# A change to a kernel

A Trainium2 kernel in raw Bass. Each change is traced through the code before it is run; then its result is given, and at the end why.

## The inputs

From the reference program:

~~~python
kernel_name = 'mk_adj_resnorm_d4_adj_r2_53b48c'
~~~

The reference program's inputs, by name, type and shape:

~~~text
x: float32 [8, 1024, 128]
adj: int32 [1024, 1024]
L0_gnn_W: float32 [8, 128, 16]
L0_gnn_a_src: float32 [8, 16]
L0_gnn_a_dst: float32 [8, 16]
L0_gnn_beta_tilde: float32 []
L0_gnn_W_out: float32 [128, 128]
L1_gnn_W: float32 [128, 128]
L1_gnn_a: float32 [256, 1]
L2_gnn_Wq: float32 [128, 128]
L2_gnn_bq: float32 [128]
L2_gnn_Wk: float32 [128, 128]
L2_gnn_bk: float32 [128]
L2_gnn_Wv: float32 [128, 128]
L2_gnn_bv: float32 [128]
L2_gnn_Wo: float32 [128, 128]
L2_gnn_bo: float32 [128]
L2_gnn_gamma: float32 [128]
L2_gnn_beta: float32 [128]
L3_gnn_wq: float32 [128, 128]
L3_gnn_bq: float32 [128]
L3_gnn_wk: float32 [128, 128]
L3_gnn_bk: float32 [128]
L3_gnn_wv: float32 [128, 128]
L3_gnn_bv: float32 [128]
L3_gnn_wo: float32 [128, 128]
L3_gnn_bo: float32 [128]
~~~

## The kernel

This version passes the check below. Parts that the changes do not touch are left out, as marked.

~~~python
import math
from contextlib import ExitStack
import concourse.bass as bass
from concourse import mybir
F32 = mybir.dt.float32
F16 = mybir.dt.float16
BF16 = mybir.dt.bfloat16
F8 = mybir.dt.float8e4
I32 = mybir.dt.int32
ALU = mybir.AluOpType
ACT = mybir.ActivationFunctionType
AX = mybir.AxisListType
P = 128
NT = 8
N = NT * P
HALF = 512
EPS_LN = 1e-5
EPS_LOG = 1e-6
FAR = 1e30
LOWEST_MAX = -6e4
DEN_FLOOR = 2.0 ** -60
SLOPE = (0.2, 0.01)
LAM = (1.0 - SLOPE[0], 1.0 - SLOPE[1])
TAU_START = 80.0
CLIP = 10.0
HD = 32
ROWS = 3 * HD
EXP_LN_SET = 6
G_TILES = 8
RHOS = 5
EDGES = 3
X_OF = {0: 0, 5: 0, 1: 1, 3: 1, 2: 2, 4: 2}
SLOT = 230.0
SIGNAL = 0.12
PSUM_USES = ("ut", "ht", "wout", "tops", "tbc", "val", "xt", "bc", "val1", "e1t", "q", "k", "v", "mx", "mt", "sc", "out")
WORK = {
    "pe": dict(tops=1.8, tbc=0.15, val=1.9, gmm=1.8, ut=1.9, ht=1.9, wout=1.9, xt=1.9, bc=1.8, val1=1.2, e1t=1.8, q=1.8, k=1.8,
               v=1.9, mx=0.48, mt=0.2, sc=0.92, den=0.9, av=0.95, out=1.9, l1mm=2.2),
    "act": dict(relu=1.25, gev=1.07, gev1=1.07, htc=1.07, rowc=1.07, rowx=1.35, wg=0.5, rs=0.55, xtc=1.07, rho1=1.4, wg1=0.45,
                hi=1.15, mrw=0.25, ex=1.04, rc=1.4),
    "dve": dict(mul=1.33, hn=1.2, xadd=1.25, xadd1=1.1, stat=3.7, gam=3.6, norm=1.7, top=1.4, tau=0.9, nk=0.1, dm=0.14, vp=0.95,
                top1=1.4, dm1=0.1, vm1=0.75, l1=2.3, lo=1.3, vb=1.25, mxr=1.25, mu=0.72, absn=0.8),
    "pool": dict(clip=1.1, ad=1.4, res=2.6),
    "sp": dict(gx=0.5, rowd=0.5, rho=0.5, edge=0.5, adjn=0.5, absd=0.5, abl=0.5, ld=0.5, st=0.5, stack=1.0, mrd=0.5),
}
LANDING = dict(gx=3.0, rowd=2.5, rho=5.0, edge=3.5, adjn=4.0, absd=3.0, abl=3.0, ld=5.0, st=3.5, stack=7.0, mrd=2.5)
class Sequences:
    def __init__(self, B):
        slots = range(B + 4)
        self.units, self.tiles, self.row_uses, self.u0, self.sums = [], [], [], [], []
        self.lds, self.xts, self.stacks, self.edges, self.absents = {0: [], 1: [], 2: []}, [], [], [], []
        for n in slots:
            for layer, b in ((2, n - 2), (3, n - 3)):
                if 0 <= b < B:
                    self.units += [(layer, b, i) for i in range(2 * NT)]
            one = 0 <= n - 1 < B
            if one:
                self.u0.append((("htc", n - 1), ("wout", n - 1)))
            for g in range(2):
                if n < B:
                    self.tiles += [(("relu", n, g, jt, q), ("gmm", n, g, jt)) for jt in range(NT) for q in range(4)]
                    self.row_uses += [(("rho", n, 4 * g + q), ("relu", n, g, NT - 1, q)) for q in range(4)]
                    self.edges += [(n, g, jt) for jt in range(NT)]
                    self.u0.append((("gev", n, g), ("ut", n, g)))
                    self.sums.append(("gev", n, g))
                if g == 0 and one:
                    self.tiles += [(("l1", n - 1, u), ("l1mm", n - 1, u | 1)) for u in range(8)]
                    self.row_uses.append((("rho1", n - 1), ("l1", n - 1, 7)))
                    for half in range(2):
                        self.u0.append((("gev1", n - 1, half), ("e1t", n - 1, half)))
                        self.sums.append(("gev1", n - 1, half))
            for i, s, b in ((0, 0, n - 1), (1, 1, n - 1), (2, 2, n - 2), (0, 5, n - 2), (1, 3, n - 3)):
                if 0 <= b < B:
                    self.lds[i].append(("ld", b, s))
            for layer, b in ((3, n - 3), (1, n - 1), (2, n - 1)):
                if 0 <= b < B:
                    self.xts.append((layer, b))
                    if layer > 1:
                        self.stacks.append((layer, b))
            if 0 <= n - 3 < B:
                self.absents += [(n - 3, it) for it in range(NT)]
        self.unit_no = {u: m for m, u in enumerate(self.units)}
        self.tile_no = {t: i for i, (t, _) in enumerate(self.tiles)}
        self.row_no = {t: i for i, (t, _) in enumerate(self.row_uses)}
    def tile_freed_by(self, stage):
        i = self.tile_no[stage]
        return self.tiles[i - G_TILES][1] if i >= G_TILES else None
    def row_freed_by(self, stage):
        i = self.row_no[stage]
        return self.row_uses[i - RHOS][1] if i >= RHOS else None
    def u0_freed_by(self, stage):
        i = [w for w, _ in self.u0].index(stage)
        return self.u0[i - 1][1] if i else None
    def sums_freed_by(self, stage):
        i = self.sums.index(stage)
        return self.sums[i - 1] if i else None
    def x_freed_by(self, stage):
        seq = self.lds[X_OF[stage[2]]]
        i = seq.index(stage)
        if not i:
            return []
        _, b, s = seq[i - 1]
        return {0: [("st", b, 0), ("xt", 1, b)], 1: [("st", b, 1), ("xt", 2, b)], 2: [("st", b, 4), ("xt", 3, b)],
                5: [("gam", b)], 3: [("st", b, 3)]}[s]
    def xT_freed_by(self, layer, b):
        i = self.xts.index((layer, b))
        if not i:
            return []
        layer, b = self.xts[i - 1]
        if layer == 1:
            return [("bc", b, 0), ("bc", b, 1), ("val1", b, 0), ("val1", b, 1)]
        return [("q", layer, b), ("k", layer, b), ("v", layer, b)]
    def parts_before(self, layer, b):
        i = self.stacks.index((layer, b))
        return self.stacks[i - 1] if i else None
    def edge_before(self, key):
        i = self.edges.index(key)
        return self.edges[i - EDGES] if i >= EDGES else None
    def absent_before(self, key):
        i = self.absents.index(key)
        return self.absents[i - 2] if i >= 2 else None
    def drained_before(self, unit):
        for layer, b, i in reversed(self.units[:self.unit_no[unit]]):
            if layer == 2:
                return layer, b, i
            if i % NT == NT - 1:
                return layer, b, i // NT
        return None
    def chunk_freed_by(self, b, i):
        for layer, b1, i1 in reversed(self.units[:self.unit_no[2, b, i]]):
            if layer == 2 and i1 % NT and i1 % 2 == i % 2:
                return "ad", b1, i1
        return None
def stages(B, seq):
    due, after, uses = {}, {}, {}
    def step(t, stage, *inputs):
        due[stage] = t
        after[stage] = [s for s in inputs if s is not None]
    def use(t, stage, freed_by, *inputs):
        step(t, stage, *inputs)
        uses[stage] = freed_by
    def when(cond, *stage):
        return stage if cond else None
    def layer_norm(t, b, s, added, *inputs):
        step(t, ("stat", b, s), added)
        step(t + 4.0, ("rs", b, s), ("stat", b, s))
        if s == 2:
            step(t + 5.0, ("gam", b), ("rs", b, s), *inputs)
        else:
            step(t + 5.0, ("norm", b, s), ("rs", b, s))
    def project(t, layer, b):
        x = ("xtc", layer, b)
        use(t, ("xt", layer, b), x, ("norm", b, 4 if layer == 3 else layer - 1))
        step(t + 2.0, x, ("xt", layer, b), *seq.xT_freed_by(layer, b))
        if layer == 1:
            use(t + 4.0, ("bc", b, 0), ("top1", b, 0), x)
            use(t + 6.0, ("bc", b, 1), ("rho1", b), x)
            step(t + 6.0, ("top1", b, 0), ("bc", b, 0), when(b, "dm1", b - 1, 1))
            step(t + 7.0, ("top1", b, 1), ("bc", b, 1), ("top1", b, 0))
            step(t + 8.0, ("rho1", b), ("top1", b, 1), seq.row_freed_by(("rho1", b)), when(b, "l1", b - 1, 7))
            for half in range(2):
                t1 = t + 9.0 + 4.0 * half
                use(t1, ("val1", b, half), ("vm1", b, half), x)
                step(t1 + 1.0, ("dm1", b, half), ("val1", b, half), ("top1", b, 0))
                step(t1 + 2.0, ("wg1", b, half), ("dm1", b, half), when(b, "l1mm", b - 1, 7))
                step(t1 + 3.0, ("vm1", b, half), ("wg1", b, half), when(b >= 3, "out", 3, b - 3))
            return
        older = seq.parts_before(layer, b)
        for i, m in enumerate("qk"):
            t1 = t + 4.0 + 4.0 * i
            use(t1, (m, layer, b), ("lo", layer, b, i), x)
            step(t1 + 1.0, ("hi", layer, b, i), (m, layer, b), when(older, "stack", *(older or ()), i))
            step(t1 + 2.0, ("lo", layer, b, i), ("hi", layer, b, i))
            step(t1 + 3.0, ("stack", layer, b, i), ("lo", layer, b, i),
                 *(("sc", layer, b - 1, 2 * NT - 1, p) for p in range(2) if b))
        use(t + 12.0, ("v", layer, b), ("vb", layer, b), x)
        step(t + 13.0, ("vb", layer, b), ("v", layer, b), when(b, "av", layer, b - 1, 2 * NT - 1))
    def main_unit(t, layer, b, i):
        m = seq.unit_no[layer, b, i]
        old = seq.drained_before((layer, b, i))
        half, jt = i // NT, i % NT
        for p in range(2):
            use(t + p, ("sc", layer, b, i, p), ("ex", layer, b, i, p), ("stack", layer, b, 0), ("stack", layer, b, 1),
                when(layer == 3, "mrd", b))
            step(t + 1.2 + p, ("ex", layer, b, i, p), ("sc", layer, b, i, p),
                 ("av", *seq.units[m - 2]) if m >= 2 else ("absn", NT - 1))
        if layer == 2:
            for p in range(2):
                step(t + 2.4 + p, ("clip", b, i, p), ("ex", 2, b, i, p))
            step(t + 4.6, ("den", b, i), ("clip", b, i, 0), ("clip", b, i, 1), when(old, "rc", *(old or ())))
            step(t + 5.6, ("av", 2, b, i), ("den", b, i), ("vb", 2, b), when(old, "mu", *(old or ())))
            step(t + 5.6, ("rc", 2, b, i), ("den", b, i))
            step(t + 7.0, ("mu", 2, b, i), ("rc", 2, b, i), ("av", 2, b, i), when(b and i == 0, "out", 2, b - 1),
                 seq.chunk_freed_by(b, i) if jt else None)
            if jt:
                step(t + 8.0, ("ad", b, i), ("mu", 2, b, i), ("ad", b, i - 1) if jt > 1 else ("mu", 2, b, i - 1))
        else:
            first = jt == 0 and old
            step(t + 4.0, ("av", 3, b, i), ("ex", 3, b, i, 0), ("ex", 3, b, i, 1), ("vb", 3, b),
                 when(jt, "av", 3, b, i - 1), when(first, "rc", *(old or ())), when(first, "mu", *(old or ())))
            if jt == NT - 1:
                step(t + 6.0, ("rc", 3, b, half), ("av", 3, b, i))
                step(t + 7.0, ("mu", 3, b, half), ("rc", 3, b, half), when(half == 0 and b + 2 < B, "l1mm", b + 2, 7),
                     when(half == 0 and b, "out", 3, b - 1))
    def gat_due(n, g, jt, q):
        return n * SLOT + (2.0 + 12.0 * jt + 3.0 * q if g == 0 else 127.0 + 12.0 * jt + 3.0 * q)
    for b in range(B):
        t = b * SLOT - 90.0
        step(t, ("gx", b), when(b, "tops", b - 1), when(b, "val", b - 1, 0), when(b, "val", b - 1, 1))
        use(t + 10.0, ("tops", b), ("rowc", b), ("gx", b))
        step(t + 11.0, ("top", b), ("tops", b), when(b, "tbc", b - 1))
        step(t + 12.0, ("rowc", b), ("top", b), when(b, "rowd", b - 1))
        use(t + 12.0, ("tbc", b), ("tau", b), ("top", b))
        step(t + 13.0, ("tau", b), ("tbc", b), when(b, "rowx", b - 1), when(b >= 2, "dm", b - 2, 1))
        step(t + 14.0, ("rowx", b), ("tau", b), ("rowc", b), when(b >= 2, "mul", b - 2, 1, NT - 1, 3))
        step(t + 15.0, ("nk", b), ("rowx", b))
        step(t + 15.0, ("rowd", b), ("rowx", b), when(b >= 2, "rho", b - 2, 7))
        for g in range(2):
            t = b * SLOT - 65.0 if g == 0 else b * SLOT + 45.0
            use(t, ("val", b, g), ("vp", b, g), ("gx", b))
            step(t + 1.0, ("dm", b, g), ("val", b, g), ("tau", b), ("wg", b, 0) if g else when(b, "wg", b - 1, 1))
            step(t + 1.5, ("wg", b, g), ("dm", b, g), ("vp", b, 0) if g else when(b, "vp", b - 1, 1),
                 when(b >= 2, "relu", b - 2, g, NT - 1, 3))
            step(t + 2.0, ("vp", b, g), ("wg", b, g), when(b, "gmm", b - 1, g, NT - 1))
            for q in range(4):
                stage = ("rho", b, 4 * g + q)
                step(gat_due(b, g, 0, q) - 8.0, stage, ("rowd", b), seq.row_freed_by(stage))
            for jt in range(NT):
                t = gat_due(b, g, jt, 0)
                older = seq.edge_before((b, g, jt))
                step(t - 8.0, ("edge", b, g, jt), when(older, "mul", *(older or ()), 3), when(not b, "rho", 0, 3))
                for q in range(4):
                    stage = ("relu", b, g, jt, q)
                    older = (jt, q - 1) if q else (jt - 1, 3)
                    step(t + 3.0 * q, stage, ("rho", b, 4 * g + q), ("nk", b), ("wg", b, g), seq.tile_freed_by(stage),
                         when(older > (0, -1), "relu", b, g, *older))
                    step(t + 3.0 * q + 1.5, ("mul", b, g, jt, q), stage, ("edge", b, g, jt),
                         when(older > (0, -1), "mul", b, g, *older))
                step(t + 12.0, ("gmm", b, g, jt), ("mul", b, g, jt, 3), ("vp", b, g),
                     ("gmm", b, g, jt - 1) if jt else seq.sums_freed_by(("gev", b, g)))
            step(t + 14.0, ("gev", b, g), ("gmm", b, g, NT - 1), seq.u0_freed_by(("gev", b, g)))
            use(t + 15.0, ("ut", b, g), ("hn", b, g), ("gev", b, g))
            step(t + 17.0, ("hn", b, g), ("ut", b, g), when(b and g == 0, "ht", b - 1))
        t0 = (b + 1) * SLOT
        step(t0 - 15.0, ("ld", b, 0), *seq.x_freed_by(("ld", b, 0)))
        use(t0 + 2.0, ("ht", b), ("htc", b), ("hn", b, 0), ("hn", b, 1))
        step(t0 + 3.0, ("htc", b), ("ht", b), seq.u0_freed_by(("htc", b)))
        use(t0 + 4.0, ("wout", b), ("xadd", b, 0), ("htc", b))
        step(t0 + 6.0, ("xadd", b, 0), ("wout", b), ("ld", b, 0))
        layer_norm(t0 + 7.0, b, 0, ("xadd", b, 0))
        step(t0 + 13.0, ("st", b, 0), ("norm", b, 0))
        project(t0 + 14.0, 1, b)
        step(t0 + 60.0, ("ld", b, 1), ("st", b, 0), *seq.x_freed_by(("ld", b, 1)))
        for u in range(8):
            t, half = t0 + 100.0 + 2.5 * u + 3.0 * (u // 4), u // 4
            step(t, ("l1", b, u), ("rho1", b), ("wg1", b, 0), ("wg1", b, 1), seq.tile_freed_by(("l1", b, u)),
                 when(u, "l1", b, u - 1))
            step(t + 2.0, ("l1mm", b, u), ("l1", b, u), ("vm1", b, 0), ("vm1", b, 1), when(u, "l1mm", b, u - 1),
                 seq.sums_freed_by(("gev1", b, half)) if u % 4 == 0 else None)
            if u % 4 == 3:
                step(t + 4.0, ("gev1", b, half), ("l1mm", b, u), seq.u0_freed_by(("gev1", b, half)))
                use(t + 5.0, ("e1t", b, half), ("xadd1", b, half), ("gev1", b, half))
                step(t + 7.0, ("xadd1", b, half), ("e1t", b, half), ("ld", b, 1), when(half, "xadd1", b, 0))
        layer_norm(t0 + 130.0, b, 1, ("xadd1", b, 1))
        step(t0 + 136.0, ("st", b, 1), ("norm", b, 1))
        project(t0 + 137.0, 2, b)
        t0 = (b + 2) * SLOT
        for i in range(2 * NT):
            main_unit(t0 + 4.0 + 7.0 * i, 2, b, i)
        step(t0 + 55.0, ("ld", b, 2), ("st", b, 1), *seq.x_freed_by(("ld", b, 2)))
        step(t0 + 56.0, ("ld", b, 5), ("st", b, 1), *seq.x_freed_by(("ld", b, 5)))
        step(t0 + 90.0, ("res", b, 2), ("ld", b, 2))
        step(t0 + 90.0, ("res", b, 5), ("ld", b, 5))
        t = t0 + 120.0
        use(t, ("out", 2, b), ("xadd", b, 2), ("ad", b, NT - 1), ("ad", b, 2 * NT - 1))
        step(t + 2.0, ("xadd", b, 2), ("out", 2, b), ("res", b, 2))
        layer_norm(t + 3.0, b, 2, ("xadd", b, 2), ("res", b, 5))
        layer_norm(t + 12.0, b, 4, ("gam", b))
        step(t + 20.0, ("st", b, 4), ("norm", b, 4))
        t0 = (b + 3) * SLOT
        project(t0 + 0.5, 3, b)
        for it in range(NT):
            older = seq.absent_before((b, it))
            step(t0 + 10.0 + 11.2 * (it - 1.5), ("abl", b, it), *(("absd", i) for i in range(NT)),
                 *(("mxr", *older, h) for h in range(4) if older))
            for h in range(4):
                t = t0 + 20.0 + 2.8 * (4 * it + h)
                use(t, ("mx", b, it, h), ("mxr", b, it, h), ("stack", 3, b, 0), ("stack", 3, b, 1))
                step(t + 0.6, ("mxr", b, it, h), ("mx", b, it, h), ("abl", b, it), when(b, "mt", b - 1))
        use(t0 + 111.0, ("mt", b), ("mrw", b), *(("mxr", b, it, h) for it in range(NT) for h in range(4)))
        step(t0 + 111.5, ("mrw", b), ("mt", b), when(b, "mrd", b - 1))
        step(t0 + 112.0, ("mrd", b), ("mrw", b), *(("sc", 3, b - 1, 2 * NT - 1, p) for p in range(2) if b))
        for i in range(2 * NT):
            main_unit(t0 + 118.0 + 6.5 * i, 3, b, i)
        step(t0 + 185.0, ("ld", b, 3), ("st", b, 4), *seq.x_freed_by(("ld", b, 3)))
        step(t0 + 195.0, ("res", b, 3), ("ld", b, 3))
        t = t0 + 225.0
        use(t, ("out", 3, b), ("xadd", b, 3), ("mu", 3, b, 0), ("mu", 3, b, 1))
        step(t + 1.0, ("xadd", b, 3), ("out", 3, b), ("res", b, 3))
        layer_norm(t + 2.0, b, 3, ("xadd", b, 3))
        step(t + 8.0, ("st", b, 3), ("norm", b, 3))
    for it in range(NT):
        step(10.0 + 12.0 * it, ("adjn", it), ("mul", 0, 0, 0, 0), when(it >= 2, "absn", it - 2))
        step(20.0 + 12.0 * it, ("absn", it), ("adjn", it), when(it >= 2, "absd", it - 2))
        step(22.0 + 12.0 * it, ("absd", it), ("absn", it))
    return in_turn(due, after, uses)
def in_turn(due, after, uses):
    engine_of = {name: engine for engine, names in WORK.items() for name in names}
    missing, followers, known = {}, {s: [] for s in due}, dict.fromkeys(due, 0.0)
    for stage, inputs in after.items():
        missing[stage] = len(inputs)
        for s in inputs:
            followers[s].append(stage)
    frees = {by: stage for stage, by in uses.items()}
    ready = {e: [] for e in WORK}
    for stage, count in missing.items():
        if not count:
            ready[engine_of[stage[0]]].append((due[stage], 0.0, stage))
    order, idle_at, free_at, half_of = {e: [] for e in WORK}, dict.fromkeys(WORK, 0.0), [0.0, 0.0], {}
    now, left = 0.0, len(due)
    while left:
        events = []
        for e in WORK:
            if idle_at[e] > now:
                events.append(idle_at[e])
                continue
            best = None
            for entry in ready[e]:
                t, known_at, stage = entry
                if known_at > now:
                    events.append(known_at)
                elif stage in uses and min(free_at) > now:
                    if min(free_at) < 1e9:
                        events.append(min(free_at))
                elif best is None or entry < best:
                    best = entry
            if best is None:
                continue
            ready[e].remove(best)
            stage = best[2]
            order[e].append(stage)
            left -= 1
            idle_at[e] = now + WORK[e][stage[0]]
            events.append(idle_at[e])
            done = idle_at[e] + LANDING.get(stage[0], SIGNAL)
            if stage in uses:
                half_of[stage] = free_at.index(min(free_at))
                free_at[half_of[stage]] = 1e9
            if stage in frees:
                free_at[half_of[frees[stage]]] = done
            for s in followers[stage]:
                known[s] = max(known[s], idle_at[e] if engine_of[s[0]] == e and e != "sp" else done)
                missing[s] -= 1
                if not missing[s]:
                    ready[engine_of[s[0]]].append((due[s], known[s], s))
        assert events or not left, "the plan cannot go on"
        if events:
            now = min(events)
    return order, half_of
def numbered(order):
    nth, count = {}, {}
    for engine in order.values():
        for stage in engine:
            count[stage[0]] = count.get(stage[0], 0) + 1
            nth[stage] = count[stage[0]]
    return nth
def build(nc, x, xT_in, adj, adjT, w0, a0s, a0d, beta0, wo0, w1, a1, w2, b2, gamma2, beta2, w3, b3, out):
    B = x.shape[0]
    seq = Sequences(B)
    order, half_of = stages(B, seq)
    nth = numbered(order)
    QSCALE = float(HD) ** -0.5
    W, BIAS = {2: w2, 3: w3}, {2: b2, 3: b3}
    psum_use, half_use, halves = {}, {}, [0, 0]
    for s in order["pe"]:
        if s[0] in PSUM_USES:
            psum_use[s] = len(psum_use) + 1
            halves[half_of[s]] += 1
            half_use[s] = halves[half_of[s]]
    sums_use = {s: i + 1 for i, s in enumerate(s for s in order["pe"] if s[0] in ("gmm", "l1mm"))}
    sums_out = {s: i + 1 for i, s in enumerate(seq.sums)}
    parts = {s: i + 1 for i, s in enumerate(seq.stacks)}
    edge_no = {s: i for i, s in enumerate(seq.edges)}
    absent_no = {s: i for i, s in enumerate(seq.absents)}
    rho_load, loads = {}, [0] * RHOS
    for i, (s, _) in enumerate(seq.row_uses):
        if s[0] == "rho":
            loads[i % RHOS] += 1
            rho_load[s] = loads[i % RHOS]
    ld_count, st_count, sts = {s: i + 1 for q in seq.lds.values() for i, s in enumerate(q)}, {}, [0] * 3
    for s in order["sp"]:
        if s[0] == "st":
            sts[X_OF[s[2]]] += 1
            st_count[s] = sts[X_OF[s[2]]]
    last_max = {b: [s for s in order["dve"] if s[:2] == ("mxr", b)][-1] for b in range(B)}
    ctx = ExitStack()
    with ctx:
        def sb(name, shape, dt=F32):
            return ctx.enter_context(nc.sbuf_tensor(name, shape, dt))
        def ps(name, shape):
            return ctx.enter_context(nc.psum_tensor(name, shape, F32))
        def sem(name):
            return ctx.enter_context(nc.semaphore(name))
        def scratch(name, shape, dt=F32):
            return nc.dram_tensor(name, shape, dt, kind="Internal").ap()
        xs_d = scratch("xs_d", [B, N, P])
        edge_d = scratch("edge_d", [NT, P, N])
        absent_d = scratch("absent_d", [NT, P, N], BF16)
        rows_d = scratch("rows_d", [2, 8, N])
        parts_d = scratch("parts_d", [2, 2, 2, 4, HD, N], F16)
        absent = sb("absent", [P, NT, N], F8)
        edges = sb("edges", [P, EDGES, N])
        ring = sb("ring", [P, G_TILES, N])
        rho = sb("rho", [P, RHOS, N])
        pair = sb("pair", [P, 4, N])
        absrow = sb("absrow", [P, 2, N], BF16)
        xb = [sb(f"xb{i}", [P, NT, P]) for i in range(3)]
        xT = sb("xT", [P, N])
        gxT = sb("gxT", [P, N])
        U0 = sb("U0", [P, N])
        H = sb("H", [P, NT, P])
        U2 = sb("U2", [P, N])
        U3 = sb("U3", [P, N])
        qs = {l: sb(f"qs{l}", [P, 4, N], F16) for l in (2, 3)}
        ks = {l: sb(f"ks{l}", [P, 4, N], F16) for l in (2, 3)}
        vals = {l: sb(f"vals{l}", [P, NT, P]) for l in (2, 3)}
        vp = [sb(f"vp{g}", [P, NT, 4, 17]) for g in range(2)]
        hilo = sb("hilo", [P, 2, 2, N], F16)
        rows = sb("rows", [8, N])
        chunk = sb("chunk", [P, 2, HALF])
        rden = sb("rden", [P, 2, HALF])
        den_log = sb("den_log", [P, HALF])
        identf = sb("identf", [P, P])
        identb = sb("identb", [P, P], BF16)
        ones = sb("ones", [P, P])
        selD = sb("selD", [P, 1])
        consts = sb("consts", [P, 4])
        wcat0 = sb("wcat0", [P, 2, 68])
        wcat1 = sb("wcat1", [P, 129])
        wsd0 = sb("wsd0", [P, 16])
        wsd1 = sb("wsd1", [P, 2])
        wout0 = sb("wout0", [P, P])
        wt = {(l, n): sb(f"w{n}{l}", [P, P]) for l in (2, 3) for n in "qkvo"}
        bcol = {(l, n): sb(f"b{n}{l}", [P, 1]) for l in (2, 3) for n in "qk"}
        bvB = {l: sb(f"bv{l}", [P, P]) for l in (2, 3)}
        boB = {l: sb(f"bo{l}", [P, P]) for l in (2, 3)}
        gammaB = sb("gammaB", [P, P])
        betaB = sb("betaB", [P, P])
        mx16 = sb("mx16", [16, 1])
        diag = sb("diag", [16, 16])
        tops = sb("tops", [P, 2, 16])
        tau = sb("tau", [P, 2, 8])
        rbias = sb("rbias", [P, 8])
        rb8 = sb("rb8", [8, 1])
        kap = sb("kap", [P, 2, 8])
        nkap = sb("nkap", [P, 2, 8])
        wj = sb("wj", [P, 2, NT, 8])
        dm = sb("dm", [P, NT, 4])
        gj = sb("gj", [P, NT, 4])
        rn = sb("rn", [P, 32])
        top1 = sb("top1", [P, 2])
        tau1 = sb("tau1", [P, 1])
        rb1 = sb("rb1", [P, 1])
        kap1 = sb("kap1", [P, 1])
        wj1 = sb("wj1", [P, NT])
        dm1 = sb("dm1", [P, NT])
        gj1 = sb("gj1", [P, NT])
        rn1 = sb("rn1", [P, 4])
        bstat = sb("bstat", [P, NT, 6])
        mvs = [sb(f"mv{i}", [P, NT, 2]) for i in range(4)]
        lnvs = [sb(f"lnv{i}", [P, NT]) for i in range(4)]
# ... lines 472 to 480 left out
        s_xr = [sem("psum0_free"), sem("psum1_free")]
# ... lines 482 to 511 left out
        s_part = [sem("q_parts_stored"), sem("k_parts_stored")]
# ... lines 513 to 540 left out
        def slot(stage):
            return psX[:, half_of[stage], :]
        def filled(stage):
            return s_xw, psum_use[stage]
        def freed(stage):
            return s_xr[half_of[stage]], half_use[stage]
        def free_sem(stage):
            return s_xr[half_of[stage]]
        def g_buf(stage):
            return ring[:, seq.tile_no[stage] % G_TILES, :]
        def rho_buf(stage):
            return rho[:, seq.row_no[stage] % RHOS, :]
        def row_freed(stage):
            user = seq.row_freed_by(stage)
            return (s_relu if user[0] == "relu" else s_l1), nth[user]
        def x_stored(b, s):
            return s_st[X_OF[s]], 16 * st_count["st", b, s]
        def x_loaded(b, s):
            return s_ld[X_OF[s]], 16 * ld_count["ld", b, s]
        def row_loaded(b, h):
            return s_rho[seq.row_no["rho", b, h] % RHOS], 16 * rho_load["rho", b, h]
        def l3d(ap):
            return ap.rearrange("p (t d) -> p t d", d=P)
        FIRST_LOADS = [
# ... lines 565 to 574 left out
        LOADS = [
# ... lines 576 to 589 left out
        def _(sp):
            for dst, src in FIRST_LOADS:
                sp.dma_start(dst, src).then_inc(s_load0, 16)
            def nodes(t, b):
                return t[b, :, :].rearrange("(t p) d -> p t d", p=P)
            edges_out = False
            for stage in order["sp"]:
                name, key = stage[0], stage[1:]
# ... lines 598 to 619 left out
                elif name == "edge":
                    b, g, jt = key
                    if not edges_out:
                        for t in range(NT):
                            sp.wait_ge(s_ed, t + 1)
                            sp.dma_start(edge_d[t, :, :], ring[:, t, :]).then_inc(s_edst, 16)
                        sp.wait_ge(s_edst, 16 * NT)
                        edges_out = True
                    i = edge_no[key] % EDGES
                    older = seq.edge_before(key)
# ... lines 630 to 642 left out
                elif name == "abl":
# ... lines 644 to 649 left out
                    if older:
                        for h in range(4):
                            sp.wait_ge(*freed(("mx", *older, h)))
                    sp.dma_start(absrow[:, i, :], absent_d[it, :, :]).then_inc(s_absl[i], 16)
                elif name == "ld":
# ... lines 655 to 665 left out
                elif name == "st":
# ... lines 667 to 674 left out
                    sp.dma_start(nodes(out if s == 3 else xs_d, b), xb[i][:, :, :]).then_inc(s_st[i], 16)
                elif name == "stack":
                    l, b, m = key
                    src = ("q", "k")[m]
                    sp.wait_ge(*freed((src, l, b)))
                    if b:
                        sp.wait_ge(*filled(("sc", l, b - 1, 0, 0)))
                    sp.dma_start(parts_d[l - 2, m, :, :, :, :].rearrange("c h d n -> (h d) c n"), hilo[:, m, :, :])\
                        .then_inc(s_part[m], 16)
                    if b:
                        for p in range(2):
                            sp.wait_ge(*filled(("sc", l, b - 1, 2 * NT - 1, p)))
                    sp.wait_ge(s_part[m], 16 * parts[l, b])
                    dst = (qs, ks)[m][l]
                    for r, part in enumerate(((0, 0, 1), (0, 1, 0))[m]):
                        sp.dma_start(dst[r * HD:(r + 1) * HD, :, :],
                                     parts_d[l - 2, m, part, :, :, :].rearrange("h d n -> d h n")).then_inc(s_stack[l], 16)
                elif name == "mrd":
                    b, = key
                    sp.wait_ge(*freed(("mt", b)))
                    if b:
                        for p in range(2):
                            sp.wait_ge(*filled(("sc", 3, b - 1, 2 * NT - 1, p)))
                    sp.dma_start(qs[3][ROWS:ROWS + 1, :, :].rearrange("p h (t i) -> p (h t) i", i=P), mrow[:, :])\
                        .then_inc(s_mr, 16)
            sp.wait_ge(s_st[1], 16 * sts[1])
        @block.gpsimd
        def _(pool):
# ... lines 703 to 712 left out
            for stage in order["pool"]:
                name, key = stage[0], stage[1:]
                if name == "clip":
                    b, i, p = key
                    tile = pair[:, 2 * (seq.unit_no[2, b, i] % 2) + p, :]
                    pool.wait_ge(*freed(("sc", 2, b, i, p)))
                    nc.gpsimd.tensor_scalar(tile, tile, math.exp(CLIP), math.exp(-CLIP), ALU.min, ALU.max).then_inc(s_clip, 1)
                elif name == "ad":
                    b, i = key
# ... lines 722 to 735 left out
        def _(act):
            act.add_instruction(mybir.InstLoadActFuncSet(name=nc.get_next_instruction_name(), act_func_set_id=EXP_LN_SET,
                                                         engine=mybir.EngineType.Activation))
            for t in range(NT):
                act.dma_start(ring[:, t, :].bitcast(I32), adjT[t * P:(t + 1) * P, :]).then_inc(s_adjT[t], 16)
# ... lines 741 to 746 left out
            def powers():
                for t in range(NT):
                    if t >= 2:
                        act.wait_ge(s_ed, t - 1)
                    act.wait_ge(s_eps, t + 1)
                    nc.scalar.activation(pair[:, 2 + t % 2, :], ring[:, t, :], ACT.Ln).then_inc(s_ln, 1)
                    act.wait_ge(s_ln, t + 1)
                    nc.scalar.activation(pair[:, 2 + t % 2, :], pair[:, 2 + t % 2, :], ACT.Exp, scale=betac[:, 1:2]).then_inc(s_pw, 1)
            made = False
            for stage in order["act"]:
                name, key = stage[0], stage[1:]
                if name == "relu":
                    if not made:
                        powers()
                        made = True
                    b, g, jt, q = key
                    h = 4 * g + q
# ... lines 764 to 851 left out
                elif name == "ex":
                    l, b, i, p = key
                    use = ("sc", l, b, i, p)
                    act.wait_ge(*filled(use))
                    m = seq.unit_no[l, b, i]
# ... lines 857 to 876 left out
        def _(dve):
            links = [0]
            def link(ins):
                links[0] += 1
                ins.then_inc(s_dv, 1)
                dve.wait_ge(s_dv, links[0])
            nc.vector.memset(psG[:, :, :], 0.0).then_inc(s_set, 1)
            dve.wait_ge(s_load0, 16 * len(FIRST_LOADS))
            link(nc.vector.tensor_scalar(betac[:, 1:2], betac[:, 0:1], -1.0, None, ALU.mult))
            nc.vector.tensor_tensor(betac[:, 1:2], betac[:, 0:1], betac[:, 1:2], ALU.min).then_inc(s_b, 1)
            dve.wait_ge(s_aset, 2)
            nc.vector.scalar_tensor_tensor(betac[:, 1:2], betac[:, 0:1], 0.0, betac[:, 3:4], ALU.max, ALU.add)\
# ... lines 889 to 895 left out
            def later_weights():
                dve.wait_ge(s_load, 16 * len(LOADS))
                for side in range(2):
                    link(nc.vector.tensor_tensor(prod, wcat1[:, 0:P], a_row[1][:, side * P:(side + 1) * P], ALU.mult))
                    link(nc.vector.tensor_reduce(wsd1[:, side:side + 1], prod, AX.X, ALU.add))
                link(nc.vector.tensor_copy(wcat1[:, P:P + 1], wsd1[:, 1:2]))
                link(nc.vector.tensor_reduce(selD[:, :], identf[:, 0:P:32], AX.X, ALU.add))
                link(nc.vector.tensor_scalar(identb[:, :], identf[:, :], FAR, None, ALU.mult))
                for l in (2, 3):
                    link(nc.vector.tensor_scalar(wt[l, "q"][:, :], wt[l, "q"][:, :], QSCALE, None, ALU.mult))
                    link(nc.vector.tensor_scalar(bcol[l, "q"][:, :], bcol[l, "q"][:, :], QSCALE, None, ALU.mult))
                nc.vector.memset(rn1[:, :], 0.0).then_inc(s_set, 1)
            def edge_tiles():
                for t in range(NT):
                    dve.wait_ge(s_adjT[t], 16)
                    raw = ring[:, t, :].bitcast(I32)
                    nc.vector.tensor_scalar(absent[:, t, :], raw, 0.0, -1.0, ALU.is_equal, ALU.mult, saturate=False)\
                        .then_inc(s_dv, 1)
                    links[0] += 1
                    nc.vector.tensor_scalar(ring[:, t, :], raw, 0.0, EPS_LOG, ALU.max, ALU.add).then_inc(s_eps, 1)
                for t in range(NT):
                    dve.wait_ge(s_pw, t + 1)
                    nc.vector.scalar_tensor_tensor(ring[:, t, :], ring[:, t, :], EPS_LOG, pair[:, 2 + t % 2, :],
                                                   ALU.is_gt, ALU.mult).then_inc(s_ed, 1)
            def statistics(src, bstat, mv):
                for t in range(NT):
                    ins = nc.vector.bn_stats(bstat[:, t, :], src[:, t, :])
                link(ins)
                for t in range(NT):
                    ins = nc.vector.bn_aggr(mv[:, t, :], bstat[:, t, :])
                ins.then_inc(s_stat, 1)
            made = False
            for stage in order["dve"]:
                name, key = stage[0], stage[1:]
                if name == "mul":
                    if not made:
                        edge_tiles()
                        later_weights()
                        made = True
                    b, g, jt, q = key
                    h = 4 * g + q
# ... lines 937 to 1116 left out
                elif name == "vb":
# ... lines 1118 to 1122 left out
                    nc.vector.tensor_tensor(vals[l][:, :, :], l3d(slot(use)),
                                            bvB[l][:, :].unsqueeze(1).broadcast_to([P, NT, P]), ALU.add).then_inc(free_sem(use), 1)
                elif name == "mxr":
                    b, it, h = key
                    use = ("mx", b, it, h)
                    a = absent_no[b, it]
                    dve.wait_ge(*filled(use))
# ... lines 1130 to 1166 left out
        def _(pe):
# ... lines 1168 to 1170 left out
            pe.wait_ge(s_set, 2)
            later = False
            for stage in order["pe"]:
                name, key = stage[0], stage[1:]
                if name == "xt" and not later:
                    pe.wait_ge(s_set, 3)
                    later = True
                if name in PSUM_USES:
                    o = slot(stage)
                    if half_use[stage] > 1:
                        pe.wait_ge(s_xr[half_of[stage]], half_use[stage] - 1)
                if name == "tops":
                    b, = key
                    pe.wait_ge(s_gx, 16 * (b + 1))
                    for i in range(2):
                        ins = mm(o[0:16, i * HALF:(i + 1) * HALF], wsd0[:, :], gxT[:, i * HALF:(i + 1) * HALF],
                                 start=True, stop=True)
                    ins.then_inc(s_xw, 1)
                elif name == "tbc":
                    b, = key
                    pe.wait_ge(s_diag, b + 1)
                    mm(o[:, 0:16], ones[0:16, :], diag[:, :], start=True, stop=True).then_inc(s_xw, 1)
                elif name == "val":
                    b, g = key
                    pe.wait_ge(s_gx, 16 * (b + 1))
                    for t in range(NT):
                        ins = mm(o[:, t * P:t * P + 68], gxT[:, t * P:(t + 1) * P], wcat0[:, g, :], start=True, stop=True)
                    ins.then_inc(s_xw, 1)
                elif name == "gmm":
# ... lines 1200 to 1224 left out
                elif name == "wout":
                    b, = key
                    pe.wait_ge(*freed(("ht", b)))
                    for t in range(NT):
                        ins = mm(o[:, t * P:(t + 1) * P], U0[:, t * P:(t + 1) * P], wout0[:, :], start=True, stop=True)
                    ins.then_inc(s_xw, 1)
                elif name == "xt":
# ... lines 1232 to 1237 left out
                elif name == "bc":
                    b, i = key
                    pe.wait_ge(*freed(("xt", 1, b)))
                    for c in range(2):
                        ins = mm(o[:, c * HALF:(c + 1) * HALF], wsd1[:, 1 - i:2 - i].broadcast_to([P, P]),
                                 xT[:, c * HALF:(c + 1) * HALF], start=True, stop=True)
                    ins.then_inc(s_xw, 1)
                elif name == "val1":
                    b, half = key
                    pe.wait_ge(*freed(("xt", 1, b)))
                    for i in range(4):
                        t = 4 * half + i
                        ins = mm(o[:, i * 2 * P:i * 2 * P + 129], xT[:, t * P:(t + 1) * P], wcat1[:, :], start=True, stop=True)
                    ins.then_inc(s_xw, 1)
                elif name == "l1mm":
# ... lines 1253 to 1271 left out
                elif name == "e1t":
# ... lines 1273 to 1276 left out
                    for t in range(4):
                        ins = mm(o[:, HALF + t:HALF + t + 1], U0[:, HALF + t * P:HALF + (t + 1) * P], selD[:, :],
                                 start=True, stop=True)
                    ins.then_inc(s_xw, 1)
                elif name in ("q", "k"):
                    l, b = key
                    pe.wait_ge(*freed(("xt", l, b)))
                    for c in range(2):
                        ins = mm(o[:, c * HALF:(c + 1) * HALF], wt[l, name][:, :], xT[:, c * HALF:(c + 1) * HALF],
                                 start=True, stop=True)
                    ins.then_inc(s_xw, 1)
                elif name == "v":
                    l, b = key
                    pe.wait_ge(*freed(("xt", l, b)))
                    for t in range(NT):
                        ins = mm(o[:, t * P:(t + 1) * P], xT[:, t * P:(t + 1) * P], wt[l, "v"][:, :], start=True, stop=True)
                    ins.then_inc(s_xw, 1)
                elif name == "mx":
                    b, it, h = key
                    if it == 0:
                        pe.wait_ge(s_stack[3], 96 * (b + 1))
                    for c in range(2):
                        ins = mm(o[:, c * HALF:(c + 1) * HALF], qs[3][0:ROWS, h, it * P:(it + 1) * P],
                                 ks[3][0:ROWS, h, c * HALF:(c + 1) * HALF], start=True, stop=True)
                    ins.then_inc(s_xw, 1)
                elif name == "mt":
                    b, = key
                    pe.wait_ge(*freed(("mx", *last_max[b][1:])))
                    nc.tensor.transpose(o[0:32, 0:P], mcol[:, :], identf[:, :]).then_inc(s_xw, 1)
                elif name == "sc":
                    l, b, i, p = key
                    half, jt = i // NT, i % NT
# ... lines 1309 to 1314 left out
                    for c in range(2):
                        h = 2 * p + c
                        mm(o[:, c * HALF:(c + 1) * HALF], ks[l][0:n_rows, h, jt * P:(jt + 1) * P],
                           qs[l][0:n_rows, h, cols], start=True, stop=False)
                        ins = mm(o[:, c * HALF:(c + 1) * HALF], identb[:, :], absent[:, jt, cols], start=False, stop=True)
                    ins.then_inc(s_xw, 1)
                elif name == "den":
# ... lines 1322 to 1328 left out
                    for h in range(4):
                        ins = mm(psU[h * 32:(h + 1) * 32, 1, :], ones[:, 0:HD],
                                 pair[:, 2 * m + h // 2, (h % 2) * HALF:(h % 2 + 1) * HALF], start=True, stop=True)
                    ins.then_inc(s_den, 1)
                elif name == "av":
# ... lines 1334 to 1337 left out
                    if i == 0:
                        pe.wait_ge(*freed(("v", l, b)))
                    first, last_ = (True, True) if l == 2 else (jt == 0, jt == NT - 1)
                    if first and old:
                        pe.wait_ge(s_mu, nth[("mu", *old)])
                    if l == 3:
                        for p in range(2):
                            pe.wait_ge(*freed(("sc", 3, b, i, p)))
                        if first and old:
                            pe.wait_ge(s_lnd, nth[("rc", *old)])
# ... lines 1348 to 1354 left out
                elif name == "out":
# ... lines 1356 to 1362 left out
                    for t in range(NT):
                        ins = mm(o[:, t * P:(t + 1) * P], src[:, t * P:(t + 1) * P], wt[l, "o"][:, :], start=True, stop=True)
                    ins.then_inc(s_xw, 1)
_INS = ['x', 'adj', 'L0_gnn_W', 'L0_gnn_a_src', 'L0_gnn_a_dst', 'L0_gnn_beta_tilde', 'L0_gnn_W_out', 'L1_gnn_W',
# ... lines 1367 to 1369 left out
def program(nc, t, out):
    build(nc, t["x"], t["xT"], t["adj"], t["adjT"], t["L0_gnn_W"], t["L0_gnn_a_src"], t["L0_gnn_a_dst"],
          t["L0_gnn_beta_tilde"], t["L0_gnn_W_out"], t["L1_gnn_W"], t["L1_gnn_a"],
          {n: t[f"L2_gnn_W{n}"] for n in "qkvo"}, {n: t[f"L2_gnn_b{n}"] for n in "qkvo"},
          t["L2_gnn_gamma"], t["L2_gnn_beta"],
          {n: t[f"L3_gnn_w{n}"] for n in "qkvo"}, {n: t[f"L3_gnn_b{n}"] for n in "qkvo"}, out)
def kernel(**inputs):
# ... lines 1377 to 1379 left out
    from concourse.bass_utils import run_bass_kernel_spmd as _run
    nc = _bacc.Bacc("TRN2", target_bir_lowering=False, num_devices=1)
    laid = {name: _np.asarray(inputs[name]) for name in _INS}
    laid["xT"] = laid["x"].transpose(0, 2, 1)
    laid["adjT"] = laid["adj"].T
# ... lines 1385 to 1390 left out
    for name, a in laid.items():
# ... lines 1392 to 1395 left out
        args[name] = nc.dram_tensor(f"in_{name}_dram", a.shape, _mybir.dt.from_np(a.dtype), kind="ExternalInput").ap()
    out = nc.dram_tensor("out_dram", inputs["x"].shape, _mybir.dt.float32, kind="ExternalOutput").ap()
# ... lines 1398 to 1401 left out
~~~

## The check

Each version is built for the chip and then run in the instruction-level simulator with its race detector on. The run must end, and the outputs must be finite and agree with the reference within bounds. A version can fail by a data race, a semaphore race, a deadlock, NaN or inf, wrong values, a read of memory that it has not written, or a refusal by the build. The simulator fills memory that was never written with NaN and refuses most reads of bytes that still belong to an earlier tile.

## Change 1, to the kernel above

~~~diff
--- before.py
+++ after.py
@@ -303,7 +303,40 @@
         step(10.0 + 12.0 * it, ("adjn", it), ("mul", 0, 0, 0, 0), when(it >= 2, "absn", it - 2))
         step(20.0 + 12.0 * it, ("absn", it), ("adjn", it), when(it >= 2, "absd", it - 2))
         step(22.0 + 12.0 * it, ("absd", it), ("absn", it))
-    return in_turn(due, after, uses)
+    for stage, freed_by in uses.items():
+        after[stage] += [s for s in held_up_by(stage, freed_by, due, after) if s not in after[stage]]
+    return in_turn(longest_first(after), after, uses)
+def longest_first(after):
+    engine_of = {name: engine for engine, names in WORK.items() for name in names}
+    missing, way = dict.fromkeys(after, 0), dict.fromkeys(after, 0.0)
+    for inputs in after.values():
+        for s in inputs:
+            missing[s] += 1
+    ends = [s for s, count in missing.items() if not count]
+    while ends:
+        stage = ends.pop()
+        name = stage[0]
+        way[stage] -= WORK[engine_of[name]][name] + LANDING.get(name, SIGNAL)
+        for s in after[stage]:
+            way[s] = min(way[s], way[stage])
+            missing[s] -= 1
+            if not missing[s]:
+                ends.append(s)
+    return way
+def held_up_by(stage, freed_by, due, after):
+    known = {stage: True}
+    def follows(s):
+        if s not in known:
+            known[s] = False
+            if due[stage] <= due[s] < due[stage] + 60.0:
+                known[s] = any([follows(q) for q in after[s]])
+        return known[s]
+    found, chain = [], [freed_by]
+    while chain:
+        for q in after[chain.pop()]:
+            if q != stage:
+                (chain if follows(q) else found).append(q)
+    return list(dict.fromkeys(found))
 def in_turn(due, after, uses):
     engine_of = {name: engine for engine, names in WORK.items() for name in names}
     missing, followers, known = {}, {s: [] for s in due}, dict.fromkeys(due, 0.0)
~~~

### Trace

1. Hunks, in order.
 - `return in_turn(due, after, uses)` is replaced: the stages in `uses` get the extra inputs that `held_up_by` finds, and priorities come from `longest_first(after)` instead of `due`.
 - `longest_first` gives each stage minus its longest remaining path.
 - `held_up_by` walks back from the stage that frees a psX half.
 - No buffer, shape, semaphore or instruction changes. What changes is `order` and `half_of`, hence `nth`, `psum_use`, `half_use` and `last_max`.

2. Can the extra inputs close a cycle, so that "the plan cannot go on" fires? `follows` calls a stage a follower only if its due time lies in [due, due+60). A true follower outside that window would be added as an input.
 - `val(0,1)`, due 45: `vp` 47, `wg` 46.5 and `dm` 46 are inside. Found: `vp(0,0)`, `tau(0)`, `wg(0,0)`, all earlier.
 - `mx`: `mxr` needs `abl`, due t0+10+11.2(it-1.5), before the mx, and `mt(b-1)`. Both are legitimately found.
 - `bc(b,1)`: `top1(b,1)` and `rho1` follow within 2. Found: `top1(b,0)`, the row's old user, `l1(b-1,7)`.
 - `e1t`: `ld(b,1)` is found; it hangs on `st(b,0)`.
 - `sc`: `ex` needs `av(m-2)` or `absn(7)`.
 - `tops(b)`: finds `tbc(b-1)` and `rowd(b-1)`.
 Each found stage is an older one. No cycle appears, and each holder of a half now has the outside inputs of its release finished.

3. Does `longest_first` cover all stages? Stages without followers seed `ends`, and counts drop once per listed input. Inputs listed twice are counted twice and decremented twice. In an acyclic graph it finishes. `way` becomes negative and smaller means longer, which fits `entry < best`.

4. Do PSUM counts survive a new order? `half_use` and `psum_use` are recomputed from `order["pe"]`, and PE waits `half_use[stage] - 1` on `s_xr[half]`. Each use is freed by one increment after which the next use of that half starts. Two engines may increment it, but only in turn. `filled` counts PE completions in PE order. These hold for any plan.

5. Unmodelled blocks are the serious question. At the first relu ACT runs `powers()`, which waits `s_ed`. DVE produces it in `edge_tiles()` at its first mul. SP's first edge waits for all eight `s_ed`. Could a DVE stage before the first mul need an ACT stage after the first relu, or an SP stage after the first edge? The plan, by hand:
 - gx(0) 0, landed 3.5; tops 3.5-5.3; top 5.42-6.82; rowc 6.94-8.01; tbc done 7.21; tau 7.21-8.11; rowx 8.23-9.58; rowd 9.70, landed 12.7.
 - val(0,0), held for tau, 8.23-10.13; dm, wg, vp(0,0) end 12.08. val(0,1), held for vp(0,0), 12.20-14.10; wg(0,1) 14.48-14.98; vp(0,1) ends 16.05.
 - rho(0,3), which gates the edges, at 12.7, then rho(0,0..2) at 13.2, 13.7, 14.2; rho(0,3) lands 18.2, rho(0,0) 18.7. First relu 18.7. First edge 18.2, landed 22.2, so first mul 22.2.
 - gx(1) at 15.2, behind rho(0,4) and before the first edge, lands 18.7. tops(1) ends near 20.5, top(1) near 22. tbc(1) follows on the other half, freed by vp(0,1), and is done near 22.4, so tau(1) comes after the first mul.
 - rowc(1) and rowx(1) fall after the first relu. nk(1) waits rowx(1), which cannot end before about 24.3, after 22.2.

6. So DVE's early stage of batch 1 is top(1) alone. It needs tops(1), tbc(0) and gx(1), none behind ACT's first relu or SP's first edge. wg(0,1), which vp(0,1) needs, is at 14.48, before 18.7. The margin is slim (nk(1)) but the circle stays open. val(1,0) is now held for gmm(0,0,7), which removes another early DVE use.

7. `if it == 0: pe.wait_ge(s_stack[3], 96 * (b + 1))` guards only row tile 0. Could mx(b,1,h) come first? mxr(it) leads to abl(it+2), so lower `it` has at least as long a path. At equality the tuple puts it=0 ahead once both are known. If abl(b,1) arrived before abl(b,0) the held mx(1) could lead; SP breaks that tie by the same tuple. For the last batch both chains are equal; between batches the chains again run in parallel. The transfers may also land before the stacks, after which the ready times are equal. It stays ordered.

8. sc order: could sc(l,b,1,*) precede sc(l,b,0,*)? In layer 2, den(i+1) needs rc(i); in layer 3, av is chained. Unit i therefore has strictly the longer path, and sc(m) is now held for av(m-2). The stack waits on `("sc", l, b - 1, 2 * NT - 1, p)` therefore still cover all earlier sc of that batch.

9. stack: `parts` follows `seq.stacks`. hi(l,b,i) has stack(older,i) as input, so the count on `s_part[m]` stays in sequence. Ring, rho and edge reuse follow fixed sequence numbers with explicit inputs, so a relu cannot take a tile before its old gmm.

10. adjn/absn: ex for m<2 names only `("absn", NT - 1)`. Odd `it` chains end in ex(2,0,0), the longest path; even chains end in abl. So SP issues adjn(1) before adjn(0), and DVE likely goes 1,0,3,2,5,4,7,6. Does absn(7) still stand for all? ex(2,0,0) comes far later, behind lo and stack of layer 2, DVE work that follows absn(6) in DVE order, because SP and DVE have gaps long before. The wait numbers for adjn, absn and absd stand in left-out lines. If they use `it` rather than `nth`, the swapped order could matter; the printed lines do not show it.

11. rc(m) against mu(m-2) on `rden` has no input in the plan. mu(m-2) leads to av(m-1) and is on the long path, so it is taken promptly. The rc wait lines are left out.

12. U3 is guarded: mu(3,b) after l1mm(b+2,7), vm1(b) after out(3,b-3). `last_max` is taken from the new DVE order, and its release follows all earlier mxr on the in-order DVE queue. DMA completion is not by issue order, as the Trainium skill states in "DMA: Bandwidth & Descriptors". The xb buffers satisfy that through st and ld inputs with a wait on each store.

13. Weighing. No certain fault is found. The riskiest places are the unmodelled start-up blocks (step 5), closed by rho(0,3) gating the first edge and by val(0,1)'s place before the first relu, and the swapped odd and even absn order, partly unseen. The forecast is that the version passes; a deadlock from an order assumption is the main alternative.

Verdict before the run: it passes the check (chance of passing: 62 in 100).

### Result

The version failed with a data race.

~~~text
RaceCondition: Single-core race (core 0)
READ(qs3) without proper synchronization with prior op WRITE(qs3) that updates stacked3 to 688, but this READ only waited on stacked3 >= 672. The prior op is SDMA packets on HWDGE queue of SP (qSPDynamicHW) engines 0,1,2,3,4,5,6,7,8,9,10,11,12,13,14,15 (#513 on engine 0).
Prior Instruction I-1453 :  SP DMACopy wait:S[q_parts_stored]>=256 out=[dt.float16@qs3_set:[[4096, 32], [1024, 4], [1, 1024]]] in=[dt.float16@parts_d_set+524288:[[1024, 32], [32768, 4], [1, 1024]]] queue=qSPDynamicHW mode=Copy oob_is_err=True cce_op=AluOpType.bypass single_packet=False ant_dge_precooked=True  update:S[stacked3]+=16
Current Instruction I-20579 :  PE Matmult wait:S[psum0_free]>=452 out=[dt.float32@psX_set:[[2048, 128], [1, 512]]] in=[dt.float16@qs3_set+2560:[[4096, 97], [1, 512]], dt.float16@ks3_set+2816:[[4096, 97], [1, 128]]] start_tensor_calc=True stop_tensor_calc=False tile_size=(128, 128) tile_position=(0, 0) 
~~~

## Trying a fix

The write is SP's: q_parts_stored 256 is the sixteenth stack, so layer 3, batch 7, and 672 to 688 is its first copy. The read is PE's: qs3 offset 2560 is head 2, second half, ks3 offset 2816 is jt 6, so sc(3,6,14,1), for which 672 is right. `stack` waits for filled sc(3,6,15,p), not for sc(3,6,14,1). Under `longest_first`, sc(3,6,15,p) leads straight to that long-path stack, whereas sc(3,6,14,1) leads through ex and av. No input orders the two, so PE can take unit 15 first and the wait misses unit 14. A repair must make unit 15's scores the last. One chain over a batch's sc stages does so for both layers, and for `mrd` and the wait on sc(l,b-1,0,0), which lean on the same order.

~~~diff
--- before.py
+++ after.py
@@ -182,5 +182,5 @@
         for p in range(2):
             use(t + p, ("sc", layer, b, i, p), ("ex", layer, b, i, p), ("stack", layer, b, 0), ("stack", layer, b, 1),
-                when(layer == 3, "mrd", b))
+                when(layer == 3, "mrd", b), when(i or p, "sc", layer, b, i - 1 + p, 1 - p))
             step(t + 1.2 + p, ("ex", layer, b, i, p), ("sc", layer, b, i, p),
                  ("av", *seq.units[m - 2]) if m >= 2 else ("absn", NT - 1))
~~~

Every sc now follows its predecessor in unit and pair order, so the count for unit 15 covers all reads of qs and ks. The new input always points to an older stage of the same batch, whose release does not need the newer one, so no cycle is expected. The priorities and the plan shift a little. Mainly a hidden order assumption in left-out waits, or one in batch 7's last layer, could still fail. Chance of passing: 72 in 100.

The patched version passed the check.

The run confirms that the chain of scores closes the race, and no second fault showed; the patched version was not run on a chip. The patch cures the fault and gives up only the freedom to reorder the `sc` stages of one layer and batch. The `mx` guard at `it == 0` still rests on priorities. Making unit 15's scores the last is not the only repair, although the try says it must be done: `stack` and `mrd` could instead name every `sc` and wait for the last in PE order, as `last_max` does. That the wait on sc(l,b-1,0,0) leans on the same order is not shown either: a count for that stage covers whatever PE waited for before it, and the waits of `sc` stand in left-out lines.

## Why change 1 failed

The rule that decides the case is the Trainium skill's, on its PSUM page: matmuls start and complete in program order, so a count covers the matmuls up to the named one and says nothing of a later one. Before the change, `due` rose with i over scores with the same inputs, which kept the last unit last on PE. On a chip, nothing would hold back the reload until unit 14's last scores had been computed, and these scores of batch 6 could be made with batch 7's q.

The trace in hindsight. Step 8 failed. It claimed, for layer 3, "Unit i therefore has strictly the longer path" from the `av` chain alone, and concluded that the stack waits "still cover all earlier sc of that batch". It never listed the followers of the last unit, although it quoted the input of `stack` that names it. In layer 3 `mrd` names it too. Holding sc(m) for av(m-2) does not order 14 before 15 once av(13) is done.

Step 7 was closed too easily. abl(b,0) hangs on mxr(b-1,6) and abl(b,1) on mxr(b-1,7), and no input orders mx(b,1,h) after mx(b,0,h). The only printed wait of `mx` on `s_stack[3]` is at `it == 0`. The patched version passed without such an input, so the order held in its plan, but priorities and ready times alone keep it.

To carry over. When a change replaces the priority that orders a queue, take each wait that names only the first or last item of a group, and look for an explicit input that keeps the others on the right side of it. Compute the new priority from every follower of that item, the next batch's reload included.
